# A change to a kernel

A Trainium2 kernel in Tile for eight cores. Each change is traced through the code before it is run; then its result is given, and at the end why.

## The inputs

From the reference program:

~~~python
kernel_name = 'mk_cond_resid_d1_seqx_r2_26c2ff'
_drawn_inputs = setup_float32
def setup_float32(seed: int=0):
    np.random.seed(seed)
    _w = jnp.asarray
    def _rec_inputs():
        import jax
        import jax.numpy as jnp
        _rk = jax.random.key(0)
        x = -0.000125 + 0.9999 * jax.random.normal(jax.random.fold_in(_rk, 1), (32, 512, 512), jnp.float32)
        _lenS = 512 - jax.random.randint(jax.random.fold_in(_rk, 7), (32,), 0, max(1, 512 // 4) + 1, jnp.int32)
        _lenS2 = 512 - jax.random.randint(jax.random.fold_in(_rk, 8), (32,), 0, max(1, 512 // 4) + 1, jnp.int32)
        cond_1024 = -0.00493535 + 1.00056 * jax.random.normal(jax.random.fold_in(_rk, 11), (32, 512), jnp.float32)
        return (x, cond_1024)
    x, cond_1024 = _rec_inputs()
    def _L0_cond_setup():
        import jax, jax.numpy as jnp
        import numpy as np
        import math
        N, T, D, H = (64, 256, 512, 512)
        def lstm_forward(x, h0, Wx, Wh, b):
            Hd = h0.shape[1]
            xW = jnp.einsum('ntd,dg->ntg', x, Wx) + b
            c0 = jnp.zeros_like(h0)
            def step(carry, xw_t):
                prev_h, prev_c = carry
                a = xw_t + prev_h @ Wh
                i = jax.nn.sigmoid(a[:, :Hd])
                f = jax.nn.sigmoid(a[:, Hd:2 * Hd])
                o = jax.nn.sigmoid(a[:, 2 * Hd:3 * Hd])
                g = jnp.tanh(a[:, 3 * Hd:])
                next_c = f * prev_c + i * g
                next_h = o * jnp.tanh(next_c)
                return ((next_h, next_c), next_h)
            (_, _), hs = jax.lax.scan(step, (h0, c0), jnp.swapaxes(xW, 0, 1))
            return jnp.swapaxes(hs, 0, 1)
        key = jax.random.key(0)
        k1, k2, k3, k4 = jax.random.split(key, 4)
        x = jax.random.normal(k1, (N, T, D), dtype=jnp.float32)
        h0 = jax.random.normal(k2, (N, H), dtype=jnp.float32)
        Wx = jax.random.normal(k3, (D, 4 * H), dtype=jnp.float32) / math.sqrt(D)
        Wh = jax.random.normal(k4, (H, 4 * H), dtype=jnp.float32) / math.sqrt(H)
        b = jnp.zeros((4 * H,), dtype=jnp.float32)
        return {'x': x, 'h0': h0, 'Wx': Wx, 'Wh': Wh, 'b': b}
    _L0_cond_all = _L0_cond_setup()
    _L0_cond_in = {k: v for k, v in _L0_cond_all.items() if k in ('Wx', 'Wh', 'b')}
    del _L0_cond_all
    return {'x': x, 'cond_1024': cond_1024, 'L0_cond_Wx': _L0_cond_in['Wx'], 'L0_cond_Wh': _L0_cond_in['Wh'], 'L0_cond_b': _L0_cond_in['b']}
def setup_float32(seed=0):
    import zlib
    import numpy as np
    out = dict(_drawn_inputs(seed))
    spreads = {'L0_cond_b': (0.0, 0.1)}
    factors = {}
    for name, (base, spread) in spreads.items():
        noise = np.random.default_rng([zlib.crc32(name.encode()), seed]).standard_normal(out[name].shape)
        drawn = base * np.exp(spread * noise) if base else spread * noise
        out[name] = jnp.asarray(drawn.astype(out[name].dtype))
    for name, factor in factors.items():
        out[name] = (out[name] * factor).astype(out[name].dtype)
    return out
def setup_inputs():
    return {k: jnp.asarray(v).astype(jnp.bfloat16) for k, v in setup_float32(0).items()}
~~~

## The kernel

This version passes the check below.

~~~python
import concourse.bass as bass
import concourse.tile as tile
from concourse import mybir
from concourse.masks import make_identity
ACTF = mybir.ActivationFunctionType
ALU = mybir.AluOpType
BF16 = mybir.dt.bfloat16
F32 = mybir.dt.float32
NB = 4
D = 512
H = 512
KC = 4
TBLK = 32
TSUB = 16
GORD = (2, 1, 0, 3)
CHUNKS = ((0, 1), (2, 3))
STEPS = 512
def input_shard_spec():
    ax = ("core_a", "core_b", "hbm")
    return {"x": (ax, None, None), "cond_1024": (ax, None)}
def kernel(tc, ins, outs):
    nc = tc.nc
    x, h0 = ins["x"], ins["cond_1024"]
    wx_d, wh_d, b_d = ins["L0_cond_Wx"], ins["L0_cond_Wh"], ins["L0_cond_b"]
    out = outs[0]
    nblk = STEPS // TBLK
    nsub = STEPS // TSUB
    NCH = len(CHUNKS)
    from contextlib import ExitStack
    with ExitStack() as es:
        const = es.enter_context(tc.tile_pool(name="const", bufs=1))
        hpool = es.enter_context(tc.tile_pool(name="hpool", bufs=3))
        xtp = es.enter_context(tc.tile_pool(name="xtp", bufs=2))
        wk = es.enter_context(tc.tile_pool(name="wk", bufs=2))
        iop = es.enter_context(tc.tile_pool(name="iop", bufs=2))
        pg = es.enter_context(tc.tile_pool(name="pg", bufs=2, space=bass.MemoryType.PSUM))
        p1 = es.enter_context(tc.tile_pool(name="p1", bufs=1, space=bass.MemoryType.PSUM))
        xn = const.tile([128, nblk, D], BF16, name="xn")
        for m in range(nblk):
            if m == 1:
                wx = const.tile([128, KC, 4 * H], BF16, name="wx")
                for k in range(KC):
                    nc.scalar.dma_start(out=wx[:, k, :], in_=wx_d[k * 128:(k + 1) * 128, :])
                wh = const.tile([128, KC, 4 * H], BF16, name="wh")
                for k in range(KC):
                    nc.sync.dma_start(out=wh[:, k, :], in_=wh_d[k * 128:(k + 1) * 128, :])
            for b in range(NB):
                nc.sync.dma_start(out=xn[b::NB, m, :], in_=x[b, m * TBLK:(m + 1) * TBLK, :])
        ident = const.tile([128, 128], BF16, name="ident")
        make_identity(nc, ident[:])
        ident5 = const.tile([128, 128], BF16, name="ident5")
        nc.vector.tensor_scalar_mul(ident5[:], ident[:], 0.5)
        h0n = const.tile([NB, H], BF16, name="h0n")
        nc.scalar.dma_start(out=h0n[:], in_=h0[:, :])
        bias = []
        ind = []
        b2 = b_d.rearrange("(g j p) -> g j p", g=4, p=128)
        for c, ch in enumerate(CHUNKS):
            n = len(ch)
            bt = const.tile([4 * n, 128], BF16, name=f"bias{c}")
            for q, g in enumerate(GORD):
                nc.scalar.dma_start(out=bt[q * n:(q + 1) * n, :], in_=b2[g, ch[0]:ch[0] + n, :])
            nc.vector.tensor_scalar_mul(bt[0:3 * n, :], bt[0:3 * n, :], 0.5)
            bias.append(bt)
            w = TSUB * NB
            it = const.tile([4 * n, 4 * n, w], BF16, name=f"ind{c}")
            nc.gpsimd.memset(it[:], 1.0)
            nc.gpsimd.affine_select(out=it[:], in_=it[:], compare_op=ALU.is_equal, fill=0.0, base=0,
                                    pattern=[[-1, 4 * n], [0, w]], channel_multiplier=1)
            ind.append(it)
        for k in range(KC):
            nc.vector.tensor_scalar_mul(wx[:, k, 0:3 * H], wx[:, k, 0:3 * H], 0.5)
        for k in range(KC):
            nc.gpsimd.tensor_scalar_mul(wh[:, k, 0:3 * H], wh[:, k, 0:3 * H], 0.25)
            nc.gpsimd.tensor_scalar_mul(wh[:, k, 3 * H:], wh[:, k, 3 * H:], 0.5)
        es.enter_context(tc.manual_schedule(engines={
            mybir.EngineType.PE, mybir.EngineType.Activation, mybir.EngineType.DVE}))
        Y = [[const.tile([128, 7, len(ch) * NB], F32, name=f"Y{c}_{p}") for p in range(2)] for c, ch in enumerate(CHUNKS)]
        for c in range(NCH):
            nc.vector.memset(Y[c][0][:, 5, :], 0.0)
        h0ps = p1.tile([128, KC, NB], BF16, name="xtps")
        for k in range(KC):
            nc.tensor.transpose(h0ps[:, k, :], h0n[:, k * 128:(k + 1) * 128], ident[0:NB, 0:NB])
        hinit = const.tile([128, KC, NB], BF16, name="hinit")
        nc.vector.tensor_scalar_mul(hinit[:], h0ps[:], 2.0)
        xT = {}
        def x_transpose(m):
            ps = p1.tile([128, KC, 128], BF16, name="xtps")
            t = xtp.tile([128, KC, TBLK, NB], BF16, name="xT")
            xT[m] = t
            def tr(k):
                nc.tensor.transpose(ps[:, k, :], xn[:, m, k * 128:(k + 1) * 128], ident[:])
                nc.scalar.copy(t[:, k, :, :].rearrange("p t b -> p (t b)"), ps[:, k, :])
            return [lambda k=k: tr(k) for k in range(KC)]
        G = {}
        def fill(n):
            tasks = []
            m, off = divmod(n * TSUB, TBLK)
            for c, ch in enumerate(CHUNKS):
                nt = 4 * len(ch)
                g = pg.tile([128, nt, TSUB, NB], F32, name=f"gates{c}")
                G[c, n] = g
                def first(g=g, c=c):
                    nc.tensor.matmul(g[:].rearrange("p r t b -> p (r t b)"), bias[c][:],
                                     ind[c][:].rearrange("p r w -> p (r w)"), start=True, stop=False,
                                     skip_group_check=True)
                tasks.append(first)
                def mm(q, jj, k, g=g, c=c, ch=ch):
                    j = ch[jj]
                    col = GORD[q] * H + j * 128
                    nc.tensor.matmul(g[:, q * len(ch) + jj, :, :], wx[:, k, col:col + 128],
                                     xT[m][:, k, off:off + TSUB, :], start=False, stop=False,
                                     skip_group_check=True)
                for q in range(4):
                    for jj in range(len(ch)):
                        for k in range(KC):
                            tasks.append(lambda q=q, jj=jj, k=k, mm=mm: mm(q, jj, k))
            return tasks
        hb = {}
        for m in range(nblk):
            pass
        def hprev(t, k):
            if t == 0:
                return hinit[:, k, :]
            m, o = divmod(t - 1, TBLK)
            return hb[m][:, k, o, :]
        def rec(t, c, ks, jjs):
            n, o = divmod(t, TSUB)
            ch = CHUNKS[c]
            for k in ks:
                for jj in jjs:
                    for q in range(4):
                        col = GORD[q] * H + ch[jj] * 128
                        nc.tensor.matmul(G[c, n][:, q * len(ch) + jj, o, :], wh[:, k, col:col + 128],
                                         hprev(t, k), start=False, stop=False, skip_group_check=True)
        def elem(t, c):
            n, o = divmod(t, TSUB)
            m, ob = divmod(t, TBLK)
            ch = CHUNKS[c]
            w = len(ch) * NB
            cur, nxt = Y[c][t % 2], Y[c][(t + 1) % 2]
            nc.scalar.activation(cur[:, 0:7:2, :].rearrange("p q (j b) -> p q j b", b=NB),
                                 G[c, n][:, :, o, :].rearrange("p (q j) b -> p q j b", q=4), ACTF.Tanh)
            pr = wk.tile([128, 2, w], F32, name=f"pr{c}")
            nc.vector.scalar_tensor_tensor(pr[:], cur[:, 2:5:2, :], 1.0, cur[:, 5:7, :], ALU.add, ALU.mult)
            nc.vector.scalar_tensor_tensor(nxt[:, 5, :], pr[:, 0, :], 0.5, pr[:, 1, :], ALU.mult, ALU.add)
            tcn = wk.tile([128, w], F32, name=f"tc{c}")
            nc.scalar.activation(tcn[:], nxt[:, 5, :], ACTF.Tanh, scale=0.5)
            nc.vector.scalar_tensor_tensor(hb[m][:, ch[0]:ch[0] + len(ch), ob, :],
                                           cur[:, 0, :].rearrange("p (j b) -> p j b", b=NB), 1.0,
                                           tcn[:].rearrange("p (j b) -> p j b", b=NB), ALU.add, ALU.mult)
        def out_tasks(m):
            ops = p1.tile([128, KC, 128], F32, name="ops")
            mine = iop.tile([128, KC, 128], BF16, name="mine")
            def piece(k):
                nc.tensor.matmul(ops[:, k, :], hb[m][:, k, :, :].rearrange("p t b -> p (t b)"), ident5[:],
                                 start=True, stop=True, skip_group_check=True)
                nc.vector.tensor_tensor(mine[:, k, :], ops[:, k, :], xn[:, m, k * 128:(k + 1) * 128], ALU.add)
            def send():
                every = iop.tile([128, 8, D], BF16, name="every")
                mf = mine[:].rearrange("p k d -> p (k d)")
                with tc.collective(replica_groups=[list(range(8))], shared_outs=[every[:]], sems=1) as cc:
                    (recv,) = cc.sems
                    cc.remote_dma_broadcast_einops(every[:], mf, remote_sem=recv, repeat="R p f -> S p R f")
                    cc.wait_inc(recv, 16, acquire=[every[:]])
                for r in range(8):
                    for b in range(NB):
                        nc.sync.dma_start(out=out[r * NB + b, m * TBLK:(m + 1) * TBLK, :],
                                          in_=every[b::NB, r, :])
            return [lambda k=k: piece(k) for k in range(KC)] + [send]
        for f in x_transpose(0):
            f()
        for f in fill(0):
            f()
        pend_fill = []
        pend_misc = []
        for t in range(STEPS):
            m, ob = divmod(t, TBLK)
            n, o = divmod(t, TSUB)
            if ob == 0:
                hb[m] = hpool.tile([128, KC, TBLK, NB], BF16, name="hb")
                if m + 1 < nblk:
                    pend_misc += x_transpose(m + 1)
                if m > 0:
                    pend_misc += out_tasks(m - 1)
            if o == 0 and n + 1 < nsub:
                pend_fill = fill(n + 1)
                per = -(-len(pend_fill) // (TSUB - 2))
            if pend_misc and ob % 2 == 1:
                pend_misc.pop(0)()
            rdy = (n + 1) * TSUB // TBLK in xT
            for _ in range(per if n + 1 < nsub else 0):
                if pend_fill:
                    pend_fill.pop(0)()
            rec(t, 0, (0, 1), (0, 1))
            rec(t, 1, (0,), (0, 1))
            rec(t, 0, (2, 3), (0, 1))
            elem(t, 0)
            rec(t, 1, (1, 2, 3), (0, 1))
            elem(t, 1)
        for f in out_tasks(nblk - 1):
            f()
~~~

## The check

Each version is built for the chip and then run in the instruction-level simulator with its race detector on. The run must end, and the outputs must be finite and agree with the reference within bounds. A version can fail by a data race, a semaphore race, a deadlock, NaN or inf, wrong values, a read of memory that it has not written, or a refusal by the build. The simulator fills memory that was never written with NaN and refuses most reads of bytes that still belong to an earlier tile. Tile gives a tile its slot at its first write; tiles of one tag take their slots in the order in which the code first writes them, while other ready work may be reordered; a deadlock over slots is found when the kernel is built.

## Change 1, to the kernel above

~~~diff
--- before.py
+++ after.py
@@ -1,5 +1,5 @@
+from contextlib import ExitStack
 import concourse.bass as bass
-import concourse.tile as tile
 from concourse import mybir
 from concourse.masks import make_identity
 ACTF = mybir.ActivationFunctionType
@@ -11,9 +11,9 @@
 H = 512
 KC = 4
 TBLK = 32
-TSUB = 16
-GORD = (2, 1, 0, 3)
 CHUNKS = ((0, 1), (2, 3))
+W = 2 * NB
+BANKS = ((0, (1, 0)), (0, (2, 3)), (1, (1, 0)), (1, (2, 3)))
 STEPS = 512
 def input_shard_spec():
     ax = ("core_a", "core_b", "hbm")
@@ -24,179 +24,180 @@
     wx_d, wh_d, b_d = ins["L0_cond_Wx"], ins["L0_cond_Wh"], ins["L0_cond_b"]
     out = outs[0]
     nblk = STEPS // TBLK
-    nsub = STEPS // TSUB
-    NCH = len(CHUNKS)
-    from contextlib import ExitStack
     with ExitStack() as es:
         const = es.enter_context(tc.tile_pool(name="const", bufs=1))
         hpool = es.enter_context(tc.tile_pool(name="hpool", bufs=3))
-        xtp = es.enter_context(tc.tile_pool(name="xtp", bufs=2))
-        wk = es.enter_context(tc.tile_pool(name="wk", bufs=2))
         iop = es.enter_context(tc.tile_pool(name="iop", bufs=2))
-        pg = es.enter_context(tc.tile_pool(name="pg", bufs=2, space=bass.MemoryType.PSUM))
+        pg = es.enter_context(tc.tile_pool(name="pg", bufs=5, space=bass.MemoryType.PSUM))
         p1 = es.enter_context(tc.tile_pool(name="p1", bufs=1, space=bass.MemoryType.PSUM))
         xn = const.tile([128, nblk, D], BF16, name="xn")
-        for m in range(nblk):
-            if m == 1:
-                wx = const.tile([128, KC, 4 * H], BF16, name="wx")
-                for k in range(KC):
-                    nc.scalar.dma_start(out=wx[:, k, :], in_=wx_d[k * 128:(k + 1) * 128, :])
-                wh = const.tile([128, KC, 4 * H], BF16, name="wh")
-                for k in range(KC):
-                    nc.sync.dma_start(out=wh[:, k, :], in_=wh_d[k * 128:(k + 1) * 128, :])
+        wx = const.tile([128, KC, 4 * H], BF16, name="wx")
+        wh = const.tile([128, KC, 4 * H], BF16, name="wh")
+        h0n = const.tile([NB, H], BF16, name="h0n")
+        xr = x.rearrange("b t d -> t b d")
+        brow = const.tile([4, 4, 128], BF16, name="brow")
+        b2 = b_d.rearrange("(g j p) -> g j p", g=4, p=128)
+        wxr = wx_d.rearrange("(k p) n -> p k n", p=128)
+        whr = wh_d.rearrange("(k p) n -> p k n", p=128)
+        def load_x(m):
             for b in range(NB):
                 nc.sync.dma_start(out=xn[b::NB, m, :], in_=x[b, m * TBLK:(m + 1) * TBLK, :])
+        load_x(0)
+        nc.scalar.dma_start(out=h0n[:], in_=h0[:, :])
+        for y, (c, gs) in enumerate(BANKS):
+            for q, g in enumerate(gs):
+                nc.scalar.dma_start(out=brow[2 * q:2 * q + 2, y, :], in_=b2[g, 2 * c:2 * c + 2, :])
+        for k in range(KC):
+            (nc.sync if k % 2 else nc.scalar).dma_start(out=wx[:, k, :], in_=wx_d[k * 128:(k + 1) * 128, :])
+        for k in range(KC):
+            (nc.sync if k % 2 else nc.scalar).dma_start(out=wh[:, k, :], in_=wh_d[k * 128:(k + 1) * 128, :])
+        for m in range(1, nblk):
+            load_x(m)
         ident = const.tile([128, 128], BF16, name="ident")
         make_identity(nc, ident[:])
-        ident5 = const.tile([128, 128], BF16, name="ident5")
-        nc.vector.tensor_scalar_mul(ident5[:], ident[:], 0.5)
-        h0n = const.tile([NB, H], BF16, name="h0n")
-        nc.scalar.dma_start(out=h0n[:], in_=h0[:, :])
-        bias = []
-        ind = []
-        b2 = b_d.rearrange("(g j p) -> g j p", g=4, p=128)
-        for c, ch in enumerate(CHUNKS):
-            n = len(ch)
-            bt = const.tile([4 * n, 128], BF16, name=f"bias{c}")
-            for q, g in enumerate(GORD):
-                nc.scalar.dma_start(out=bt[q * n:(q + 1) * n, :], in_=b2[g, ch[0]:ch[0] + n, :])
-            nc.vector.tensor_scalar_mul(bt[0:3 * n, :], bt[0:3 * n, :], 0.5)
-            bias.append(bt)
-            w = TSUB * NB
-            it = const.tile([4 * n, 4 * n, w], BF16, name=f"ind{c}")
-            nc.gpsimd.memset(it[:], 1.0)
-            nc.gpsimd.affine_select(out=it[:], in_=it[:], compare_op=ALU.is_equal, fill=0.0, base=0,
-                                    pattern=[[-1, 4 * n], [0, w]], channel_multiplier=1)
-            ind.append(it)
-        for k in range(KC):
-            nc.vector.tensor_scalar_mul(wx[:, k, 0:3 * H], wx[:, k, 0:3 * H], 0.5)
-        for k in range(KC):
-            nc.gpsimd.tensor_scalar_mul(wh[:, k, 0:3 * H], wh[:, k, 0:3 * H], 0.25)
-            nc.gpsimd.tensor_scalar_mul(wh[:, k, 3 * H:], wh[:, k, 3 * H:], 0.5)
+        ind = const.tile([4, 4, TBLK * NB], BF16, name="ind")
+        nc.gpsimd.memset(ind[:], 1.0)
+        nc.gpsimd.affine_select(out=ind[:], in_=ind[:], compare_op=ALU.is_equal, fill=0.0, base=0,
+                                pattern=[[-1, 4], [0, TBLK * NB]], channel_multiplier=1)
         es.enter_context(tc.manual_schedule(engines={
             mybir.EngineType.PE, mybir.EngineType.Activation, mybir.EngineType.DVE}))
-        Y = [[const.tile([128, 7, len(ch) * NB], F32, name=f"Y{c}_{p}") for p in range(2)] for c, ch in enumerate(CHUNKS)]
-        for c in range(NCH):
-            nc.vector.memset(Y[c][0][:, 5, :], 0.0)
+        EFI = [[const.tile([128, 2, W, 2], F32, name=f"efi{c}_{p}") for p in range(2)] for c in range(2)]
+        GZ = [[const.tile([128, W, 2], F32, name=f"gz{c}_{p}") for p in range(2)] for c in range(2)]
+        SO = [[const.tile([128, W], F32, name=f"so{c}_{p}") for p in range(2)] for c in range(2)]
+        cps = p1.tile([128, 2, 2, 3 * W], F32, name="cps")
+        for c in range(2):
+            for p in range(2):
+                nc.vector.memset(GZ[c][p][:], 0.0)
+            nc.vector.memset(cps[:, c, 1, :], 0.0)
+        def cstate(c, p):
+            return cps[:, c, p, 0:2 * W].rearrange("p (w two) -> p w two", two=2)
         h0ps = p1.tile([128, KC, NB], BF16, name="xtps")
         for k in range(KC):
             nc.tensor.transpose(h0ps[:, k, :], h0n[:, k * 128:(k + 1) * 128], ident[0:NB, 0:NB])
         hinit = const.tile([128, KC, NB], BF16, name="hinit")
-        nc.vector.tensor_scalar_mul(hinit[:], h0ps[:], 2.0)
-        xT = {}
+        nc.vector.tensor_copy(hinit[:], h0ps[:])
+        xT = const.tile([128, KC, STEPS, NB], BF16, name="xT")
         def x_transpose(m):
-            ps = p1.tile([128, KC, 128], BF16, name="xtps")
-            t = xtp.tile([128, KC, TBLK, NB], BF16, name="xT")
-            xT[m] = t
+            st = {}
             def tr(k):
-                nc.tensor.transpose(ps[:, k, :], xn[:, m, k * 128:(k + 1) * 128], ident[:])
-                nc.scalar.copy(t[:, k, :, :].rearrange("p t b -> p (t b)"), ps[:, k, :])
+                if k == 0:
+                    st["ps"] = p1.tile([128, KC, TBLK, NB], BF16, name="xtps")
+                ps = st["ps"]
+                nc.tensor.transpose(ps[:, k, :, :].rearrange("p t b -> p (t b)"), xn[:, m, k * 128:(k + 1) * 128], ident[:])
+                nc.scalar.copy(xT[:, k, m * TBLK:(m + 1) * TBLK, :], ps[:, k, :, :])
             return [lambda k=k: tr(k) for k in range(KC)]
-        G = {}
-        def fill(n):
+        cur = [None] * 4
+        def fill(y, t0, nt):
+            c, gs = BANKS[y]
+            g = pg.tile([128, 4, TBLK, NB], F32, name="gates")
             tasks = []
-            m, off = divmod(n * TSUB, TBLK)
-            for c, ch in enumerate(CHUNKS):
-                nt = 4 * len(ch)
-                g = pg.tile([128, nt, TSUB, NB], F32, name=f"gates{c}")
-                G[c, n] = g
-                def first(g=g, c=c):
-                    nc.tensor.matmul(g[:].rearrange("p r t b -> p (r t b)"), bias[c][:],
-                                     ind[c][:].rearrange("p r w -> p (r w)"), start=True, stop=False,
-                                     skip_group_check=True)
-                tasks.append(first)
-                def mm(q, jj, k, g=g, c=c, ch=ch):
-                    j = ch[jj]
-                    col = GORD[q] * H + j * 128
-                    nc.tensor.matmul(g[:, q * len(ch) + jj, :, :], wx[:, k, col:col + 128],
-                                     xT[m][:, k, off:off + TSUB, :], start=False, stop=False,
-                                     skip_group_check=True)
-                for q in range(4):
-                    for jj in range(len(ch)):
-                        for k in range(KC):
-                            tasks.append(lambda q=q, jj=jj, k=k, mm=mm: mm(q, jj, k))
-            return tasks
+            def mmb(r):
+                nc.tensor.matmul(g[:, r, 0:nt, :], brow[:, y, :], ind[:, r, 0:nt * NB].rearrange("p (t b) -> p t b", b=NB),
+                                 start=(r == 0), stop=False, skip_group_check=True)
+            def mm(r, k):
+                col = gs[r // 2] * H + (2 * c + r % 2) * 128
+                nc.tensor.matmul(g[:, r, 0:nt, :], wx[:, k, col:col + 128], xT[:, k, t0:t0 + nt, :],
+                                 start=False, stop=False, skip_group_check=True)
+            for r in range(4):
+                tasks.append(lambda r=r: mmb(r))
+                for k in range(KC):
+                    tasks.append(lambda r=r, k=k: mm(r, k))
+            return tasks, (g, t0, nt)
         hb = {}
-        for m in range(nblk):
-            pass
         def hprev(t, k):
             if t == 0:
                 return hinit[:, k, :]
             m, o = divmod(t - 1, TBLK)
             return hb[m][:, k, o, :]
-        def rec(t, c, ks, jjs):
-            n, o = divmod(t, TSUB)
-            ch = CHUNKS[c]
-            for k in ks:
-                for jj in jjs:
-                    for q in range(4):
-                        col = GORD[q] * H + ch[jj] * 128
-                        nc.tensor.matmul(G[c, n][:, q * len(ch) + jj, o, :], wh[:, k, col:col + 128],
-                                         hprev(t, k), start=False, stop=False, skip_group_check=True)
-        def elem(t, c):
-            n, o = divmod(t, TSUB)
+        def rec(t, y, ks, rs):
+            c, gs = BANKS[y]
+            g, t0, nt = cur[y]
+            for r in rs:
+                col = gs[r // 2] * H + (2 * c + r % 2) * 128
+                for k in ks:
+                    nc.tensor.matmul(g[:, r, t - t0, :], wh[:, k, col:col + 128], hprev(t, k),
+                                     start=False, stop=False, skip_group_check=True)
+        def gate(t, y, q):
+            g, t0, nt = cur[y]
+            return g[:, 2 * q:2 * q + 2, t - t0, :]
+        def jb(ap):
+            return ap.rearrange("p (j b) -> p j b", b=NB)
+        def elem_fi(t, c):
+            p = t % 2
+            g, t0, nt = cur[2 * c]
+            nc.scalar.activation(EFI[c][p][:, :, :, 0].rearrange("p q (j b) -> p (q j) b", b=NB), g[:, :, t - t0, :], ACTF.Sigmoid)
+            nc.vector.tensor_tensor(EFI[c][p][:, 1, :, 1], EFI[c][p][:, 0, :, 0], cstate(c, 1 - p)[:, :, 1], ALU.mult)
+        def elem_go(t, c):
+            p = t % 2
             m, ob = divmod(t, TBLK)
-            ch = CHUNKS[c]
-            w = len(ch) * NB
-            cur, nxt = Y[c][t % 2], Y[c][(t + 1) % 2]
-            nc.scalar.activation(cur[:, 0:7:2, :].rearrange("p q (j b) -> p q j b", b=NB),
-                                 G[c, n][:, :, o, :].rearrange("p (q j) b -> p q j b", q=4), ACTF.Tanh)
-            pr = wk.tile([128, 2, w], F32, name=f"pr{c}")
-            nc.vector.scalar_tensor_tensor(pr[:], cur[:, 2:5:2, :], 1.0, cur[:, 5:7, :], ALU.add, ALU.mult)
-            nc.vector.scalar_tensor_tensor(nxt[:, 5, :], pr[:, 0, :], 0.5, pr[:, 1, :], ALU.mult, ALU.add)
-            tcn = wk.tile([128, w], F32, name=f"tc{c}")
-            nc.scalar.activation(tcn[:], nxt[:, 5, :], ACTF.Tanh, scale=0.5)
-            nc.vector.scalar_tensor_tensor(hb[m][:, ch[0]:ch[0] + len(ch), ob, :],
-                                           cur[:, 0, :].rearrange("p (j b) -> p j b", b=NB), 1.0,
-                                           tcn[:].rearrange("p (j b) -> p j b", b=NB), ALU.add, ALU.mult)
+            nc.scalar.activation(jb(GZ[c][p][:, :, 1]), gate(t, 2 * c + 1, 1), ACTF.Tanh)
+            nc.scalar.activation(jb(SO[c][p][:]), gate(t, 2 * c + 1, 0), ACTF.Sigmoid)
+            nc.vector.tensor_tensor_scan(cps[:, c, p, 0:2 * W], GZ[c][p][:].rearrange("p w two -> p (w two)"),
+                                         EFI[c][p][:, 1, :, :].rearrange("p w two -> p (w two)"), 0.0, ALU.mult, ALU.add)
+            th = cps[:, c, p, 2 * W:3 * W]
+            nc.scalar.activation(th, cstate(c, p)[:, :, 1], ACTF.Tanh)
+            nc.vector.tensor_tensor(hb[m][:, 2 * c:2 * c + 2, ob, :], jb(SO[c][p][:]), jb(th), ALU.mult)
         def out_tasks(m):
-            ops = p1.tile([128, KC, 128], F32, name="ops")
-            mine = iop.tile([128, KC, 128], BF16, name="mine")
+            st = {}
             def piece(k):
-                nc.tensor.matmul(ops[:, k, :], hb[m][:, k, :, :].rearrange("p t b -> p (t b)"), ident5[:],
+                if k == 0:
+                    st["ops"] = p1.tile([128, KC, 128], F32, name="ops")
+                    st["mine"] = iop.tile([128, KC, 128], BF16, name="mine")
+                nc.tensor.matmul(st["ops"][:, k, :], hb[m][:, k, :, :].rearrange("p t b -> p (t b)"), ident[:],
                                  start=True, stop=True, skip_group_check=True)
-                nc.vector.tensor_tensor(mine[:, k, :], ops[:, k, :], xn[:, m, k * 128:(k + 1) * 128], ALU.add)
+                nc.vector.tensor_tensor(st["mine"][:, k, :], st["ops"][:, k, :], xn[:, m, k * 128:(k + 1) * 128], ALU.add)
             def send():
                 every = iop.tile([128, 8, D], BF16, name="every")
-                mf = mine[:].rearrange("p k d -> p (k d)")
+                mf = st["mine"][:].rearrange("p k d -> p (k d)")
                 with tc.collective(replica_groups=[list(range(8))], shared_outs=[every[:]], sems=1) as cc:
                     (recv,) = cc.sems
                     cc.remote_dma_broadcast_einops(every[:], mf, remote_sem=recv, repeat="R p f -> S p R f")
                     cc.wait_inc(recv, 16, acquire=[every[:]])
-                for r in range(8):
-                    for b in range(NB):
-                        nc.sync.dma_start(out=out[r * NB + b, m * TBLK:(m + 1) * TBLK, :],
-                                          in_=every[b::NB, r, :])
+                orr = out[:, m * TBLK:(m + 1) * TBLK, :].rearrange("(r b) t d -> b t r d", b=NB)
+                for b in range(NB):
+                    nc.sync.dma_start(out=orr[b], in_=every[b::NB, :, :])
             return [lambda k=k: piece(k) for k in range(KC)] + [send]
-        for f in x_transpose(0):
+        for f in x_transpose(0) + x_transpose(1):
             f()
-        for f in fill(0):
-            f()
-        pend_fill = []
-        pend_misc = []
+        for y in range(4):
+            tasks, cur[y] = fill(y, 0, 8 * (y + 1))
+            for f in tasks:
+                f()
+        pend_fill, pend_misc = [], []
+        nxt = None
         for t in range(STEPS):
             m, ob = divmod(t, TBLK)
-            n, o = divmod(t, TSUB)
             if ob == 0:
                 hb[m] = hpool.tile([128, KC, TBLK, NB], BF16, name="hb")
-                if m + 1 < nblk:
-                    pend_misc += x_transpose(m + 1)
+                if m + 2 < nblk:
+                    pend_misc += x_transpose(m + 2)
                 if m > 0:
                     pend_misc += out_tasks(m - 1)
-            if o == 0 and n + 1 < nsub:
-                pend_fill = fill(n + 1)
-                per = -(-len(pend_fill) // (TSUB - 2))
+            if t % 8 == 0:
+                y = (t // 8) % 4
+                t0 = t + 8
+                if t0 < STEPS:
+                    pend_fill, nxt = fill(y, t0, min(TBLK, STEPS - t0))
             if pend_misc and ob % 2 == 1:
                 pend_misc.pop(0)()
-            rdy = (n + 1) * TSUB // TBLK in xT
-            for _ in range(per if n + 1 < nsub else 0):
+            for _ in range(3):
                 if pend_fill:
                     pend_fill.pop(0)()
-            rec(t, 0, (0, 1), (0, 1))
-            rec(t, 1, (0,), (0, 1))
-            rec(t, 0, (2, 3), (0, 1))
-            elem(t, 0)
-            rec(t, 1, (1, 2, 3), (0, 1))
-            elem(t, 1)
+            rec(t, 0, (0, 1), range(4))
+            rec(t, 1, (0, 1), range(4))
+            rec(t, 3, (0, 1), range(4))
+            rec(t, 0, (2, 3), range(4))
+            elem_fi(t, 0)
+            rec(t, 1, (2, 3), range(4))
+            elem_go(t, 0)
+            rec(t, 2, (0, 1), range(4))
+            rec(t, 2, (2, 3), range(4))
+            elem_fi(t, 1)
+            rec(t, 3, (2, 3), range(4))
+            elem_go(t, 1)
+            if t % 8 == 7 and nxt is not None:
+                assert not pend_fill
+                cur[(t // 8) % 4] = nxt
+                nxt = None
         for f in out_tasks(nblk - 1):
             f()
~~~

### Trace

1. Hunks in order.
   - Header: `ExitStack` is imported at the top, the `tile` import goes, `TSUB`/`GORD` go, and `W = 8` and `BANKS` appear.
   - Pools: `xtp` and `wk` go; `pg` gets `bufs=5` with one tag `gates`.
   - Loads: `h0n`, `brow`, `wx`, `wh` and `xn` are reordered over the two queues. All scaling by 0.5, 0.25 and 2.0 goes, with `ident5`.
   - `ind` becomes one [4,4,128] tile.
   - State: `EFI`, `GZ`, `SO` in SBUF; `cps` in PSUM.
   - `xT` becomes one const tile; `x_transpose` and `out_tasks` allocate inside their first task.
   - `fill`, `rec`, `elem_fi`, `elem_go` and the main loop are rewritten with staggered banks.
   - Output DMAs: 4 per block instead of 32.

2. Does PSUM fit? `gates` is 4*32*4 fp32 = 2048 B, one bank, times 5. `p1` has `cps` (2*2*24*4 = 384 B, padded to a bank), `xtps` (1024 B) and `ops` (2048 B): 3 banks. The sum is 8 of 8. SBUF grows by little: `xT` is 4*512*4*2 = 16 KiB and two pools are gone, so no total is needed.

3. Are removed names still used? `tile.` is not referenced; `bass.MemoryType` still has its import. `ident5`, `bias`, `G` and `NCH` have no remaining reader. `xr`, `wxr`, `whr` are only unused views.

4. Bias rows. `brow[2 * q:2 * q + 2, y, :]` receives `b2[g, 2 * c:2 * c + 2, :]`, so row r = 2q+jj holds gate gs[r//2], block 2c+r%2. `ind` keeps 1 where p - r = 0, so `mmb(r)` yields row r in every column. `mm` and `rec` use column `gs[r // 2] * H + (2 * c + r % 2) * 128`, the same mapping. All 16 rows of the four banks are loaded by eight DMAs.

5. Does `start=(r == 0)` cover enough? `mmb(0)` writes row 0 only, and `nt` may be 8. The Trainium skill's PSUM page says the first matmul clears the bits of the whole 2 KiB bank over the quadrants written; M=128 covers all four. Rows 1 to 3 then find clear bits and `mmb(r)` overwrites; each `mm` and `rec` afterwards finds set bits and adds. Each tile fills its own bank, so no other group is open there. Columns beyond `nt` are not read.

6. Staggering. Before the loop: y=0 covers 0..7, y=1 0..15, y=2 0..23, y=3 0..31. At t=0, y=0, t0=8, nt=32 is created. It has 4*(1+4) = 20 tasks, three per step: done at t=6, so the assert at t=7 holds and `cur[0]` is replaced. At t=8 y=1 gets t0=16 while its old tile ends at 15. At t=16 y=2 gets 24, at t=24 y=3 gets 32, at t=32 y=0 gets 40 while its old tile covers 8..39. End: t=472 gives y=3, t0=480, nt=32; t=480 y=0, 488, 24; t=488 y=1, 496, 16; t=496 y=2, 504, 8. At t=504 t0=512, no fill and `nxt` is None. Every `t - t0` stays in range.

7. Can five slots deadlock? Four are live, the fifth is the next. The sixth tile is first written at t=8 on PE; the first tile's last reader is `elem_fi(7, 0)` on ACT, whose producers on PE come before t=8. That wait always resolves, and the same holds at each later swap. No cycle forms.

8. Are the columns of `xT` written before `mm` reads them? Blocks 0 and 1 are transposed before the loop. In block m, the transposes of m+2 are popped at ob=1,3,5,7. A fill at t=32m+24 reads 32m+32..32m+63, block m+1 only, completed a block earlier. At t=32m the range ends at 32m+39, also block m+1. The name exists in time, and the copies come earlier in program order, so Tile orders them. Column order: partition t*4+b of `xn` becomes (t b), which matches the view of `ps`.

9. Misc queue: 4+5 = 9 tasks per block against 16 pops. `send` of block m-1 runs at ob=17. `hb` with three slots: `hb[m]` takes the slot of `hb[m-3]`, whose last reader ran in block m-2. Tiles `ops`, `mine` and `xtps` are now created at their first task, so creation and first write go in the same order. Order of `xtps`: `h0ps`, then blocks, each block released after its ACT copies.

10. Cell arithmetic. With gs=(1,0), `EFI[:,0,:,0]` is f and `EFI[:,1,:,0]` is i. DVE writes `EFI[:,1,:,1]` = f*c_prev. `GZ` is (0, g) pairs. The scan multiplies the state by `GZ` and adds `EFI[:,1]`: the even element gives 0*state + i, the odd one g*i + f*c. That is c, read by `cstate(...)[:, :, 1]`. `gate(..., 1)` is g (3), `gate(..., 0)` is o (2). h = sig(o)*tanh(c). Weights, bias, h0 and `ident` are all unscaled, so removing every factor is consistent.

11. First reads. At t=0 `cstate(c, 1)` was set by `memset(cps[:, c, 1, :], 0.0)`. Even elements of all four `GZ` are zeroed and never overwritten, since ACT writes only `[:, :, 1]`. `EFI[:,0,:,1]` is never written; does something read it? The scan takes `[:, 1, :, :]` and the multiply `[:, 0, :, 0]`, so nothing does.

12. Operand legality. The multiply in `elem_fi` has one PSUM input (`cstate`); the `hb` multiply has one (`th`); the scan has two SBUF inputs, both from partition 0, and an fp32 PSUM output. ACT writes `th` as fp32 in PSUM. The skill's PSUM page allows one PSUM tensor input on VectorE and 4-byte writes. The merge "p (q j) b" on EFI: q step is 16, j step 8 with count 2, so it folds to one dim of step 8, count 4.

13. Bank conflicts on `cps`: both chunks, ACT and DVE, share one bank. They are one tile, and Tile serializes same-bank pairs of engines within a tensor, so chunk 1's tanh cannot meet chunk 0's multiply. In `gates`, PE writes and ACT reads of one bank are likewise within one tile; different y are different banks.

14. Completeness before each gate read: `elem_fi(t,0)` follows bank 0 with k 0..3; `elem_go(t,0)` follows bank 1 (2,3); bank 2 is complete before `elem_fi(t,1)`; bank 3 before `elem_go(t,1)`. `hprev` reads `hb` of t-1, fully written in the previous trip.

15. Output: `orr[b]` is [32 t, 8 r, 512], and `every[b::NB, :, :]` is [32, 8, 512]; partition t*4+b matches. The collective, its semaphore and its wait are unchanged, and `mine` = h + x needs no 0.5.

16. Weighing: no fault was met. The riskiest new access is the accumulation on banks whose first matmul covers only row 0; `start=(r == 0)` on a tile that owns a whole bank closes it. The tight count is PSUM at exactly 8 banks. What remains is builder acceptance of the scan into PSUM and of the merged views. The forecast is a pass.

Verdict before the run: it passes the check (chance of passing: 86 in 100).

### Result

The version passed the check.

## Why change 1 passed

A near version read memory that it had not written, or went out of bounds:

~~~text
concourse.bass_interp.WorkerFailure: Worker process crashed during simulation: 1 (exit code 1), 2 (exit code 1), 3 (exit code 1), 4 (exit code 1), 5 (exit code 1), 6 (exit code 1), 7 (exit code 1)
Worker 1 raised RuntimeError: Attempt to read data for sbuf tensor xT_175 (id: 26) accessed memory that's partially uninitialized
(The other workers' errors are in this exception's `raised`, and on stderr.)
~~~

From that version to this one:

~~~diff
--- before.py
+++ after.py
@@ -15,5 +15,5 @@
 W = 2 * NB
 BANKS = ((0, (1, 0)), (0, (2, 3)), (1, (1, 0)), (1, (2, 3)))
-STEPS = 64
+STEPS = 512
 def input_shard_spec():
     ax = ("core_a", "core_b", "hbm")
@@ -158,5 +158,5 @@
                     nc.sync.dma_start(out=orr[b], in_=every[b::NB, :, :])
             return [lambda k=k: piece(k) for k in range(KC)] + [send]
-        for f in x_transpose(0):
+        for f in x_transpose(0) + x_transpose(1):
             f()
         for y in range(4):
@@ -170,6 +170,6 @@
             if ob == 0:
                 hb[m] = hpool.tile([128, KC, TBLK, NB], BF16, name="hb")
-                if m + 1 < nblk:
-                    pend_misc += x_transpose(m + 1)
+                if m + 2 < nblk:
+                    pend_misc += x_transpose(m + 2)
                 if m > 0:
                     pend_misc += out_tasks(m - 1)
@@ -179,8 +179,7 @@
                 if t0 < STEPS:
                     pend_fill, nxt = fill(y, t0, min(TBLK, STEPS - t0))
-                per = 3
-            if pend_misc and (ob < 4 or ob % 2 == 1):
+            if pend_misc and ob % 2 == 1:
                 pend_misc.pop(0)()
-            for _ in range(3 if ob >= 4 or t < 4 else 3):
+            for _ in range(3):
                 if pend_fill:
                     pend_fill.pop(0)()
~~~

The easiest place to break is the order between `xT` writes and the fills that run ahead. At t=0, `pend_fill, nxt = fill(y, t0, min(TBLK, STEPS - t0))` starts a tile with t0=8 and 32 columns, so each `mm` reads steps 8..39, eight of them in block 1. `for f in x_transpose(0) + x_transpose(1):` writes both blocks before the loop. Later fills in block m reach at most 32m+63, still block m+1. `x_transpose(m + 2)` keeps the transposes one block ahead, finished at ob=7 of the block before the one whose fills first read them.

The near version transposed only block 0 before the loop and queued block m+1 in block m. At t=0 its `ob < 4 or ob % 2 == 1` let out only `tr(0)` of block 1. Three fill tasks followed: `mmb(0)`, `mm(0, 0)`, `mm(0, 1)`. The last reads k=1, steps 8..39, while 32..39 were to be written at t=1. It is likely the read in the message, "partially uninitialized" on `xT`; the message names no instruction.

The rule comes from the check and the message: a read that the code places before the write of those bytes meets unwritten memory. Dependency tracking does not move a later write ahead of it.

The trace in hindsight. The forecast was right. Step 8 decided it: "Blocks 0 and 1 are transposed before the loop", with the range ending at 32m+39 for the first fill and 32m+63 for the last, closes exactly the fault the near version met. Step 9 is too broad: its nine tasks and `send` at ob=17 hold for blocks 1 to 13, while blocks 14 and 15 queue no transposes and run `send` at ob=9, which harms nothing. Recounted: 20 tasks at three per step end at t=6, eight PSUM banks are used, and the last fill is at t=496 with 8 columns. Step 16 named the row-0 start as the riskiest access rather than the `xT` order, though step 8 had closed that order. The doubt it left, builder acceptance of the scan into PSUM and of the merged views, is settled for the build and simulator; a chip run is not run.

To carry over. When a fill is made to run further ahead of the loop, compute the highest step each first fill reads and check that the producer of that block, for every k, stands earlier in the code.
